# A change to a kernel

A Trainium2 kernel in raw Bass. Each change is traced through the code before it is run; then its result is given, and at the end why.

## The inputs

From the reference program:

~~~python
kernel_name = 'mk_flamingo_gated_d1_seqx_r4_55e778'
~~~

The reference program's inputs, by name, type and shape:

~~~text
x: float32 [4, 512, 512]
itok_BxS_13_99985: int32 [4, 512]
ctx_2048: float32 [4, 512, 512]
g_xattn: float32 [1]
g_ffn: float32 [1]
L0_ffn_gate_w: float32 [1408, 512]
L0_ffn_up_w: float32 [1408, 512]
L0_ffn_down_w: float32 [512, 1408]
L0_ffn_gate_s: float32 [1408]
L0_ffn_up_s: float32 [1408]
L0_ffn_down_s: float32 [512]
~~~

## The kernel

This version passes the check below. Parts that the changes do not touch are left out, as marked.

~~~python
from contextlib import ExitStack
import concourse.bass as bass
from concourse import mybir
from concourse.bass import ds
F32 = mybir.dt.float32
F32R = mybir.dt.float32r
FP16 = mybir.dt.float16
I32 = mybir.dt.int32
U32 = mybir.dt.uint32
U16 = mybir.dt.uint16
ALU = mybir.AluOpType
ACT = mybir.ActivationFunctionType
AX = mybir.AxisListType.X
P = 128
TOKENS = 2048
D = 512
KC = D // P
EXPERTS = 4
VOCAB = 25000
PER_EXPERT = VOCAB // EXPERTS
TILES = TOKENS // P
STEPS = TILES + EXPERTS - 1
CT = TOKENS // P
INTER = 1408
IC = INTER // P
BLOCK = 4
# ... lines 27 to 34 stand in the diff
STATS_AT = 10
PIECES_AT = 2
NORM_AT = 14
PACKED = 15
EPS = 1e-5
PASSES = [(0, 0), (1, 0), (0, 1)]
CTX_WORDS = EXPERTS * KC * 2 * D
# ... lines 42 to 48 stand in the diff
ON_POOL = [(1, 2), (1, 3), (2, 0), (2, 1), (2, 2), (3, 0), (3, 1)]
# ... lines 50 to 58 stand in the diff
    scratch = nc.dram_tensor("x1_rows", [2 * TOKENS + STEPS * P, WIDE], F32).ap()
    ctx_v = ctxT.rearrange("e (c p) f -> e p c f", p=P)
    turned = nc.dram_tensor("turned_rows", [TURNED, QUADS, P, P], F32).ap()
    gu_v = guT.rearrange("(s p h) n -> s h p n", s=2, h=KC)
    dw_v = dwT.rearrange("(c p) h -> c p h", p=P)
    x1_v = scratch[0:TOKENS, :].rearrange("(t p) h -> p t h", p=P)
    with ExitStack() as ctx:
        def sb(name, shape, dt):
            return ctx.enter_context(nc.sbuf_tensor(name, shape, dt))
        def psum(name):
            return ctx.enter_context(nc.psum_tensor(name, [P, D], F32))
# ... lines 70 to 76 stand in the diff
        parts = sb("parts", [P, 4, D], F32R)
        junk = sb("junk", [P, PIECE], FP16)
        rows = sb("rows", [P, ROWS, WIDE], F32)
        xn = sb("xn", [P, D], F32)
        sh = sb("sh", [P, D], F32)
        tmp_base = nc.sbuf_base
        tmp = sb("tmp", [P, D], F32)
        dsb = sb("dsb", [P, D], F32)
        ident = sb("ident", [P, P], F32)
        bn = sb("bn", [P, 2, 6], F32)
        mv = sb("mv", [P, 1 + BLOCK, 2], F32)
        ve = sb("ve", [P, 1 + BLOCK], F32)
        rstd = sb("rstd", [P, 1 + BLOCK], F32)
        half = sb("half", [P, 1], F32)
        gs = sb("gs", [P, 2, IC], F32)
        lo_sums = sb("lo_sums", [P, CHECKS], F32)
        loose = sb("loose", [P, 2], F32)
        flag = sb("flag", [1, 1], I32)
        gg = sb("gg", [P, 2], F32)
        tg = sb("tg", [P, 2], F32)
        gidx = sb("gidx", [P, STEPS], U32)
        sidx = sb("sidx", [P, STEPS], U32)
        tiles = sb("tiles", [1, 2, STEPS], I32)
        packed = sb("packed", [1, 2], I32)
        inow = sb("inow", [P, 1], U32)
        hp = [nc.alloc_sbuf_tensor_at(f"hp{n}", [P, 2, D], F32R, offset=at) for n, at in enumerate(
            (parts_base, parts_base + 2 * D * 4, work_base + IC * 2 * D * 4))]
        spare = work_base + (CTX_WORDS + XBUF_WORDS // 2) * 4
        down_junk = nc.alloc_sbuf_tensor_at("down_junk", [P, D], FP16, offset=tmp_base)
# ... lines 106 to 111 stand in the diff
        ctx_in = nc.alloc_sbuf_tensor_at("ctx_in", [P, EXPERTS, KC, D], F32,
                                         offset=wgu_base + wgu_bytes - ctx_in_bytes)
        route_at = [wgu_base + 3 * 2 * INTER * 4]
        def rt(name, shape, dt):
            count = 1
            for n in shape[1:]:
                count *= n
            at = route_at[0]
            route_at[0] = (at + count * (2 if dt == FP16 else 4) + 31) // 32 * 32
            assert route_at[0] <= wgu_base + wgu_bytes - ctx_in_bytes
            return nc.alloc_sbuf_tensor_at(name, shape, dt, offset=at)
        ids_i = rt("ids_i", [P, CT], I32)
        bound = rt("bound", [P, EXPERTS - 1, CT], I32)
        at_least = rt("at_least", [P, EXPERTS + 1, CT], FP16)
        of = rt("of", [P, EXPERTS, CT], FP16)
        ones_f = rt("ones_f", [P, EXPERTS * CT], FP16)
        seen = rt("seen", [P, 1 + EXPERTS * CT], FP16)
# ... lines 129 to 131 left out
        half_tile = rt("half_tile", [P, 2, EXPERTS], FP16)
        rounded = rt("rounded", [P, EXPERTS], F32)
        gap = rt("gap", [P, EXPERTS], F32)
        pad = rt("pad", [1, EXPERTS], F32)
        pad_end = rt("pad_end", [1, EXPERTS], F32)
        own_rank = rt("own_rank", [P, EXPERTS, CT], F32)
        rank = rt("rank", [P, CT], F32)
        slots = [rt(f"slots{n}", [P, CT], F32) for n in range(EXPERTS - 1)]
# ... lines 140 to 157 left out
        z_ps, y_ps, g_ps, u_ps = bank[0], bank[1], bank[0], bank[1]
        acc_ps = bank[2:6]
        xt_ps, ht_ps = bank[6], bank[7]
        def hslot(c):
            return hp[2 if c == IC - 1 else c % 2]
# ... lines 163 to 170 stand in the diff
            return (bank[0], bank[6])[i]
        def up_ps(i):
            return (bank[1], bank[7])[i]
        def xbuf(b):
            base = CTX_WORDS - XBUF_WORDS * (b % 2)
            return work[:, ds(base, XBUF_WORDS)]
        def xpart(b, u, s):
            base = CTX_WORDS - XBUF_WORDS * (b % 2)
            return work[:, ds(base + (2 * u + s) * D, D)]
        def tile_x(s):
            return parts[:, s, :]
        def tile_h(s):
            return parts[:, 2 + s, :]
# ... lines 184 to 192 stand in the diff
            return work[:, (c * 2 + s) * D:(c * 2 + s + 1) * D]
        names = """ids_in small_in consts route_pe route_sb route_step tables_ready low_ready first_ready
            row_landed w_hi w_lo down_hi down_lo  stored rows_a rows_b
            bn_parts bn_mv var_ready rstd_ready xn_ready xt_done xhi_ready xlo_ready
            bn0_parts bn0_mv var0_ready rstd0_ready xn0_ready xt0_done xhi0_ready xlo0_ready
            z_done y_done silu_ready h_ready ht_done early_index early_row xn_out xq_in xt_ready hhi_ready hlo_ready u_done rows_ready
            scaled gates_ready dsb_ready ctx_hi ctx_lo out_stored  held
            check_landed sums_done checks_done loose_step loose_ready loose_counted flag_ready
            acc_done table_loaded first_half xt_half xhi_half pads token_in pool_ctx_lo""".split()
        S = {n: sem(n) for n in names}
        slot_landed = [sem(f"slot_landed{n}") for n in range(RING)]
        ctx_landed = [sem(f"ctx_landed{e}") for e in range(EXPERTS)]
        down_landed = [sem(f"down_landed{n}") for n in range(4)]
        last_stored = [sem(f"last_stored{t}") for t in range(BLOCK)]
        def hold(eng):
            eng.sem_inc(S["held"])
        block = ctx.enter_context(nc.Block(no_gpsimd_drain=True))
        @block.sync
        def _(sp):
            sp.dma_start(ids_i[:, :], ids).then_inc(S["ids_in"], 16)
            for e in range(2):
                sp.dma_start(ctx_in[:, e], ctx_v[e]).then_inc(ctx_landed[e], 16)
            sp.wait_ge(slot_landed[ring_slot(0)], 16)
            for e in range(2, EXPERTS):
                sp.dma_start(ctx_in[:, e], ctx_v[e]).then_inc(ctx_landed[e], 16)
            for s, src in enumerate((gate_s, up_s)):
                sp.dma_start(gs[:, s, :], src).then_inc(S["small_in"], 16)
            sp.wait_ge(S["table_loaded"], 1)
            for s, src in enumerate((g_x, g_f)):
                sp.dma_start(gg[:, s:s + 1], src.partition_broadcast(P)).then_inc(S["small_in"], 16)
            sp.dma_start(dsb[:, :], down_s.partition_broadcast(P)).then_inc(S["small_in"], 16)
            sp.wait_ge(slot_landed[ring_slot(2)], 16)
            def weight_row(r):
                if r:
                    sp.wait_ge(S["row_landed"], 16 * r)
                sp.dma_start(wraw[:, r, 1, :], gu_v[r // KC, r % KC]).then_inc(S["row_landed"], 16)
            def check_row(c):
                if c:
                    sp.wait_ge(S["check_landed"], 16 * c)
                if c >= 2:
                    sp.wait_ge(S["checks_done"], c)
                sp.dma_start(checked[:, c % 2, :], dw_v[c]).then_inc(S["check_landed"], 16)
            weight_row(0)
            check_row(0)
            check_row(1)
            weight_row(1)
            check_row(2)
            weight_row(2)
            check_row(3)
# ... lines 242 to 251 stand in the diff
                if b == 0:
# ... lines 253 to 279 stand in the diff
                else:
                    sp.wait_ge(S["down_lo"], c - 3)
                sp.dma_start(rows[:, down_slot(c), 0:D], dw_v[c]).then_inc(down_landed[c % 4], 16)
            sp.wait_ge(S["down_lo"], IC)
            for b in range(1, BLOCKS):
                if b > 1:
                    sp.wait_ge(S["out_stored"], 16 * BLOCK * (b - 1))
                load_half(b, 0)
                load_half(b, 1)
                for t in range(BLOCK):
                    turn_rows(AHEAD + BLOCK * (b - 1) + t)
            sp.wait_ge(S["out_stored"], 16 * BLOCK * (BLOCKS - 1))
            for t in range(BLOCK):
                sp.wait_ge(last_stored[t], 16)
        @block.gpsimd
        def _(pool):
            exact = dict(allow_small_or_imprecise_dtypes=True)
            pool.memset(half[:, :], -0.5).then_inc(S["consts"], 1)
            pool.iota(bound[:, :, :], pattern=[[PER_EXPERT, EXPERTS - 1], [0, CT]], base=PER_EXPERT,
# ... lines 299 to 317 left out
            pool.iota(shifts[:, :], pattern=[[2, PACKED]], base=0, channel_multiplier=0)\
                .then_inc(S["consts"], 1)
            pool.memset(ident[:, :], 0.0).then_inc(S["consts"], 1)
            pool.wait_ge(S["consts"], 15)
            pool.affine_select(out=ident[:, :], in_=ident[:, :], compare_op=ALU.not_equal, fill=1.0,
# ... lines 323 to 336 stand in the diff
                    pool.wait_ge(S["ctx_hi"], KC * e + c + 1)
# ... lines 338 to 345 stand in the diff
                pool.tensor_tensor(rstd[:, 0:1], ve[:, 0:1], half[:, :], ALU.pow)\
                    .then_inc(S["rstd_ready"], 1)
            def first_inverse_std():
                pool.wait_ge(S["var0_ready"], BLOCK)
                pool.tensor_tensor(rstd[:, 1:1 + BLOCK], ve[:, 1:1 + BLOCK],
                                   half[:, :].to_broadcast([P, BLOCK]), ALU.pow).then_inc(S["rstd0_ready"], 1)
# ... lines 352 to 360 stand in the diff
            gather(1)
# ... lines 362 to 370 stand in the diff
            inverse_std(2)
            gather(4)
            pool.wait_ge(S["xn_ready"], 3)
            ctx_lo(2, 5)
            inverse_std(3)
            pool.wait_ge(S["early_row"], 16)
            gather(5)
            pool.wait_ge(S["token_in"], 6)
            pool.wait_ge(S["tables_ready"], 3)
# ... lines 380 to 396 stand in the diff
            for b in range(BLOCKS):
                if b + 1 < BLOCKS:
                    for t in range(BLOCK):
                        inverse_std(STEPS + BLOCK * b + t)
                for u in range(BLOCK):
                    n, t = BLOCK * b + u, (u + 2) % BLOCK
                    pool.wait_ge(S["rows_ready"], STEPS + n + 1)
                    if b + 1 < BLOCKS:
                        if n:
                            pool.wait_ge(S["out_stored"], 16 * n)
                        done = S["out_stored"]
# ... lines 408 to 414 stand in the diff
            act.wait_ge(S["consts"], 1)
            act.activation(gg[:, 0:1], half[:, :], ACT.Silu).then_inc(S["table_loaded"], 1)
            def ctx_hi(e, chunks=range(KC)):
                act.wait_ge(ctx_landed[e], 16)
                for c in chunks:
# ... lines 420 to 427 left out
            def turned_hi(k):
                act.wait_ge(S["xt_ready"], k - (ON_PE - 1))
                act.activation(tile_x(0), turned_x(True), ACT.Copy).then_inc(S["xhi_ready"], 1)
            def next_x_hi(b, t):
                act.wait_ge(S["xt_ready"], AHEAD + BLOCK * (b - 1) + t + 1)
# ... lines 433 to 440 left out
            def weight_hi(q):
                act.wait_ge(S["row_landed"], act.snap(16 * (q // 2 + 1)))
                hold(act)
                at = ds(q % 2 * PIECE, PIECE)
                act.activation(wgu[:, ds(q // 2, 1), 0, at], wraw[:, ds(q // 2, 1), 1, at], ACT.Copy)\
                   .then_inc(S["w_hi"], 1)
            def low_half(words):
                return words.bitcast(U16)[:, :, ::2]
            def weight_check(q):
                act.wait_ge(S["sums_done"], act.snap(q + 1))
                hold(act)
                act.activation(junk[:, :], low_half(wraw[:, ds(q // 2, 1), 1, ds(q % 2 * PIECE, PIECE)]),
                               ACT.Abs, accum_out=lo_sums[:, ds(q, 1)]).then_inc(S["sums_done"], 1)
            def down_check(c):
# ... lines 455 to 458 left out
                act.activation(down_junk[:, :], low_half(checked[:, ds(c % 2, 1), :]),
                               ACT.Abs, accum_out=lo_sums[:, ds(c + PIECES, 1)])\
# ... lines 461 to 473 left out
            ctx_hi(2, range(2, KC))
# ... lines 475 to 477 left out
            act.activation(tg[:, :], gg[:, :], ACT.Tanh).then_inc(S["gates_ready"], 1)
            ctx_hi(3)
            def step(k, on_pe=False):
                h_hi(k - 1)
                weight_hi(k - PIECES_AT)
                weight_check(k - PIECES_AT)
                silu(k)
                if on_pe:
                    x_hi(k + 1)
                else:
                    turned_hi(k + 1)
            with act.Fori(PIECES_AT, ON_PE - 1) as k:
                step(k, on_pe=True)
                down_check(k - PIECES_AT)
            with act.Fori(ON_PE - 1, IC + PIECES_AT) as k:
                step(k)
                down_check(k - PIECES_AT)
            for k in range(IC + PIECES_AT, 15):
                step(k)
# ... lines 497 to 502 stand in the diff
            weight_check(15)
            silu(17)
            turned_hi(18)
            h_hi(17)
# ... lines 507 to 511 left out
            def down_hi(c):
                act.wait_ge(down_landed[c % 4], 16 * (c // 4 + 1))
                act.activation(down_w(c, 0), rows[:, down_slot(c), 0:D], ACT.Copy).then_inc(S["down_hi"], 1)
# ... lines 515 to 524 left out
            def end_half(e):
                n = STEPS + IC * (BLOCKS - 1) + IC - 2
                (c, i), part = ends[e], token_half(e % 2)
                act.wait_ge(S["hlo_ready"], n + max(e - 1, 0))
                act.wait_ge(S["z_done"], n + e + 1)
                act.activation(sh[:, part], gate_ps(e % 2)[:, token_half(i)], ACT.Silu,
                               scale=gs[:, 0, c:c + 1]).then_inc(S["silu_ready"], 1)
                act.wait_ge(S["h_ready"], n + e + 1)
                act.activation(hslot(c)[:, 0, token_half(i)], sh[:, part], ACT.Copy)\
                   .then_inc(S["hhi_ready"], 1)
            def mlp_block(b, first=False, last=False):
                for c in range(IC - 2 if last else IC):
                    chunk(b, c, turns=c in TURN_AT and not last)
                    if first:
                        for d in range(3 * c, min(3 * c + 3, IC)):
                            down_hi(d)
            mlp_block(0, first=True)
            with act.Fori(1, BLOCKS - 1) as b:
                mlp_block(b)
            mlp_block(BLOCKS - 1, last=True)
# ... lines 545 to 547 left out
        def _(dve):
# ... lines 549 to 553 left out
            def over_tile(a):
                return a[:, :].unsqueeze(1).to_broadcast([P, STEPS, CT])
            dve.memset(at_least[:, 0, :], 1.0)
            dve.memset(at_least[:, EXPERTS, :], 0.0)
# ... lines 558 to 561 left out
            then(dve.tensor_tensor(at_least[:, 1:EXPERTS, :],
                                   ids_i[:, :].unsqueeze(1).to_broadcast([P, EXPERTS - 1, CT]),
                                   bound[:, :, :], ALU.is_ge))
            dve.tensor_tensor(of[:, :, :], at_least[:, 0:EXPERTS, :], at_least[:, 1:EXPERTS + 1, :],
# ... lines 566 to 569 left out
            count_up, count = bank[2][:, 0:EXPERTS], bank[2][:, EXPERTS:2 * EXPERTS]
# ... lines 571 to 573 left out
            then(dve.tensor_tensor(own_rank[:, :, :], of[:, :, :], bank[3][:, 0:EXPERTS * CT]
                                   .rearrange("p (e c) -> p e c", e=EXPERTS), ALU.mult))
            dve.scalar_tensor_tensor(out=gap[:, :], in0=rounded[:, :], scalar=ROUND, in1=count,
# ... lines 577 to 579 left out
            for e in range(EXPERTS - 1):
# ... lines 581 to 591 left out
            for h in (slice(0, CT // 2), slice(CT // 2, CT)):
                dve.tensor_tensor(is_low[:, :, h],
                                  minus_low[:, h].unsqueeze(1).to_broadcast([P, P, CT // 2]),
# ... lines 595 to 600 left out
            dve.tensor_tensor_scan(pad_end[:, :], at_least[0:1, 0, 0:EXPERTS], pad[:, :], 0.0,
                                   ALU.mult, ALU.add)
            dve.wait_ge(S["route_pe"], 3)
            dve.tensor_copy(gidx[:, 0:1], bank[4][:, 0:1]).then_inc(S["first_ready"], 1)
# ... lines 605 to 614 left out
            def ctx_lo(n_from, n_to):
                for e, c in ON_VECTOR[n_from:n_to]:
                    dve.wait_ge(S["ctx_hi"], KC * e + c + 1)
                    dve.tensor_tensor(ctx_w(e, c, 1), ctx_in[:, e, c, :], ctx_w(e, c, 0).bitcast(F32),
                                      ALU.subtract).then_inc(S["ctx_lo"], 1)
            ctx_lo(0, 1)
            of_slot = bank[5][:, 0:2 * STEPS]
            dve.wait_ge(S["route_pe"], 4)
            dve.tensor_copy(gidx[:, 1:STEPS], of_slot[:, 1:STEPS]).then_inc(S["tables_ready"], 1)
# ... lines 624 to 629 left out
            ctx_lo(1, 3)
            def store_table():
                then(dve.scalar_tensor_tensor(out=empty[:, :], in0=of_slot[:, STEPS:], scalar=0.0,
                                              in1=dump[:, :], op0=ALU.is_equal, op1=ALU.mult))
# ... lines 634 to 644 stand in the diff
                dve.bn_aggr(mv[:, 0, :], bn[:, 0, :]).then_inc(S["bn_mv"], 1)
# ... lines 646 to 660 stand in the diff
            def first_stats(t):
                if t % 2 == 0:
                    dve.wait_ge((S["rows_a"], S["rows_b"])[t // 2], 16)
                dve.bn_stats(bn[:, 1, :], rows[:, row_slot(0, t), 0:D]).then_inc(S["bn0_parts"], 1)
                dve.wait_ge(S["bn0_parts"], t + 1)
                dve.bn_aggr(mv[:, 1 + t, :], bn[:, 1, :]).then_inc(S["bn0_mv"], 1)
                dve.wait_ge(S["bn0_mv"], t + 1)
                dve.tensor_scalar(ve[:, 1 + t:2 + t], mv[:, 1 + t, 1:2], EPS, None, ALU.add)\
                   .then_inc(S["var0_ready"], 1)
            def first_norm(t):
                if t == 0:
                    dve.wait_ge(S["rstd0_ready"], 1)
                elif t < BLOCK - 1:
                    dve.wait_ge(S["xt0_done"], t)
                dve.tensor_scalar((tmp, xn)[t // (BLOCK - 1)][:, :], rows[:, row_slot(0, t), 0:D],
                                  mv[:, 1 + t, 0:1], rstd[:, 1 + t:2 + t],
# ... lines 677 to 686 left out
            def landed(k):
                dve.wait_ge(slot_landed[ring_slot(k)], 16 * (k // RING + 1))
            def hidden(k):
                dve.wait_ge(S["silu_ready"], k + 1)
                dve.tensor_tensor(sh[:, :], z_ps[:, :], sh[:, :], ALU.mult).then_inc(S["h_ready"], 1)
            def h_lo(k):
                dve.wait_ge(S["hhi_ready"], k + 1)
# ... lines 694 to 703 stand in the diff
                dve.wait_ge(S["xlo_ready"], n + ON_PE)
                order = "p (g h b) -> p g h b" if expert else "p (g b h) -> p g h b"
                dve.transpose(turned_x(expert).rearrange("p (h a g) -> p g h a", h=KC, g=QUADS),
                              quarter_rows(expert).rearrange(order, g=QUADS, h=KC))\
                   .then_inc(S["xt_ready"], 1)
            def turned_lo(k):
                dve.wait_ge(S["xhi_ready"], k + 1)
                dve.tensor_tensor(tile_x(1), turned_x(True), tile_x(0).bitcast(F32), ALU.subtract)\
# ... lines 712 to 755 stand in the diff
                    part = slice(i * HALF, (i + 1) * HALF)
                    dve.wait_ge(S[ready], 1)
                    low = dve.tensor_tensor(tile_x(1)[:, part], first_xt(i), tile_x(0)[:, part].bitcast(F32),
# ... lines 759 to 811 stand in the diff
            first_norm(1)
            first_x_lo(0)
            step(16)
            first_x_lo(1)
            h_lo(16)
            turn(18 - ON_PE, True)
# ... lines 818 to 824 left out
            hidden(17)
# ... lines 826 to 834 left out
            hidden(18)
# ... lines 836 to 838 left out
            def weight_lo(c):
                at = slice(c * P, (c + 1) * P)
                dve.tensor_tensor(wgu[:, :, 1, at], wraw[:, :, 1, at], wgu[:, :, 0, at].bitcast(F32),
                                  ALU.subtract).then_inc(S["w_lo"], 1)
            def down_lo(c):
                dve.wait_ge(S["down_hi"], c + 1)
                dve.tensor_tensor(down_w(c, 1), rows[:, down_slot(c), 0:D], down_w(c, 0).bitcast(F32),
                                  ALU.subtract).then_inc(S["down_lo"], 1)
# ... lines 847 to 857 left out
            def end_half(e):
                n = STEPS + IC * (BLOCKS - 1) + IC - 2
                (c, i), part = ends[e], token_half(e % 2)
                dve.wait_ge(S["silu_ready"], n + e + 1)
                dve.wait_ge(S["u_done"], n - STEPS + e + 1)
                dve.scalar_tensor_tensor(out=sh[:, part], in0=up_ps(e % 2)[:, token_half(i)],
                                         scalar=gs[:, 1, c:c + 1], in1=sh[:, part],
                                         op0=ALU.mult, op1=ALU.mult).then_inc(S["h_ready"], 1)
                dve.wait_ge(S["hhi_ready"], n + e + 1)
                dve.tensor_tensor(hslot(c)[:, 1, token_half(i)], sh[:, part],
                                  hslot(c)[:, 0, token_half(i)].bitcast(F32), ALU.subtract)\
                   .then_inc(S["hlo_ready"], 1)
# ... lines 870 to 876 stand in the diff
                dve.wait_ge(S["xn_out"], 16 * n)
                dve.tensor_scalar(xn[:, :], rows[:, ds(row_slot(b, t), 1), 0:D], mv[:, 0, 0:1], rstd[:, 0:1],
                                  ALU.subtract, ALU.mult).then_inc(S["xn_ready"], 1)
            def next_turn(b, t):
                turn(AHEAD + BLOCK * (b - 1) + t, False)
# ... lines 882 to 886 left out
            def scale(b, u):
                n = BLOCK * b + u
                buf = (tmp, xn)[u % 2]
# ... lines 890 to 892 left out
                dve.tensor_tensor(buf[:, :].unsqueeze(1), acc_ps[u][:, :].unsqueeze(1),
                                  dsb[:, :].unsqueeze(1), ALU.mult).then_inc(S["scaled"], 1)
            def add(b, u):
                at = row_slot(b, (u + 2) % BLOCK)
                dve.wait_ge(S["scaled"], BLOCK * (b + 1) + u + 1)
                dve.tensor_tensor(rows[:, ds(at, 1), 0:D], rows[:, ds(at, 1), 0:D],
                                  (tmp, xn)[u % 2][:, :].unsqueeze(1), ALU.add)\
# ... lines 900 to 908 left out
            def mlp_block(b, first=False, last=False):
                for c in range(IC - 2 if last else IC):
                    if c in PREP_AT and not last:
# ... lines 912 to 914 left out
                    if c in TURN_AT and not last:
                        next_turn(b + 1, TURN_AT[c])
                    if c in PREP_AT and not last:
                        next_norm(b + 1, PREP_AT[c])
                    if c in TURN_AT and not last:
                        next_x_lo(b + 1, TURN_AT[c])
                    product(b, c)
                    if first and c + 1 < IC:
                        weight_lo(c + 1)
                    product_lo(b, c)
                    if first:
                        for d in range(3 * c, min(3 * c + 3, IC)):
                            down_lo(d)
                    if first and c == IC - 1:
                        dve.tensor_scalar(dsb[:, :], dsb[:, :], tg[:, 1:2], None, ALU.mult)\
                           .then_inc(S["dsb_ready"], 1)
                    if c == 0 and not first:
# ... lines 932 to 935 left out
            mlp_block(0, first=True)
            with dve.Fori(1, BLOCKS - 1) as b:
                mlp_block(b)
            mlp_block(BLOCKS - 1, last=True)
# ... lines 940 to 946 left out
        def _(pe):
            def per_expert(first):
                return seen[:, first:first + (EXPERTS - 1) * CT + 1:CT].unsqueeze(1).to_broadcast([P, 2, EXPERTS])
            counts = bank[2][:, 0:2 * EXPERTS].rearrange("p (a e) -> p a e", a=2)
# ... lines 951 to 953 left out
            so_far = bank[3][:, 0:EXPERTS * CT]
# ... lines 955 to 972 left out
            def first_turn_x(t):
                pe.wait_ge(S["xn0_ready"], t + 1)
                for c in range(KC):
                    mm = pe.transpose(bank[2 + t][:, c * P:(c + 1) * P],
                                      every_fourth((tmp, xn)[t // (BLOCK - 1)], c), ident[:, :])
                mm.then_inc(S["xt0_done"], 1)
            def turn_x(m):
# ... lines 980 to 982 left out
                for c in range(KC):
                    mm = pe.transpose(xt_ps[:, c * P:(c + 1) * P], xn[:, c * P:(c + 1) * P], ident[:, :])
                mm.then_inc(S["xt_done"], 1)
            def ctx_low_ready(e, c):
                made, sem = (ON_POOL, "pool_ctx_lo") if (e, c) in ON_POOL else (ON_VECTOR, "ctx_lo")
                return S[sem], made.index((e, c)) + 1
            def expert_product(out_ps, part, e, hi_ready, lo_ready, ctx_of=None, half_ready=None):
                last = len(PASSES) * KC - 1
                for n in range(last + 1):
                    (s, w), c = PASSES[n // KC], n % KC
                    if n == 0 and half_ready:
                        pe.wait_ge(*half_ready)
                    if n == (KC // 2 if half_ready else 0):
                        pe.wait_ge(*hi_ready)
                    if n == KC:
                        pe.wait_ge(*lo_ready)
                    if n >= 2 * KC and ctx_of is not None:
                        pe.wait_ge(*ctx_low_ready(ctx_of, c))
                    mm = pe.matmul(out_ps[:, :], part(s)[:, c * P:(c + 1) * P], ctx_w(e, c, w),
                                   start=n == 0, stop=n == last)
                return mm
            def expert(k):
                return pe.value_load(tiles[0:1, 0, ds(k, 1)], min_val=0, max_val=EXPERTS - 1)
            def first_product(k, e=None, ctx_of=None, half_ready=None):
                e = expert(k) if e is None else e
                expert_product(z_ps, tile_x, e, (S["xhi_ready"], k + 1),
                               (S["xlo_ready"], k + 1), ctx_of, half_ready).then_inc(S["z_done"], 1)
            def turn_h(k):
                pe.wait_ge(S["h_ready"], k + 1)
                for c in range(KC):
                    mm = pe.transpose(ht_ps[:, c * P:(c + 1) * P], sh[:, c * P:(c + 1) * P], ident[:, :])
                mm.then_inc(S["ht_done"], 1)
            def second_product(k, tiles_done=1, e=None):
                e = expert(k) if e is None else e
                if not isinstance(k, int) or k:
                    pe.wait_ge(S["rows_ready"], k)
                expert_product(y_ps, tile_h, e, (S["hhi_ready"], k + 1), (S["hlo_ready"], k + 1))\
                    .then_inc(S["y_done"], tiles_done)
            def keep_busy(count):
                for _ in range(count):
# ... lines 1023 to 1025 left out
            for c in range(KC):
                pe.wait_ge(S[("first_half", "xn_ready")[c // 2]], 1)
                mm = pe.transpose((xt_ps, ht_ps)[c // 2][:, c * P:(c + 1) * P], xn[:, c * P:(c + 1) * P], ident[:, :])
# ... lines 1029 to 1038 left out
            def expert_step(k, e=None, e_before=None, ctx_of=None, first=None, turns=False):
# ... lines 1040 to 1043 left out
                if first is not None:
                    first_turn_x(first)
                turn_h(k)
            def experts_at(k):
                by = pe.snap(2 * (k - 1))
                return [pe.snap((word >> by) & (EXPERTS - 1), min_val=0, max_val=EXPERTS - 1)
                        for word in (these, ones_before)]
            for k in range(1, EXPERTS):
                expert_step(k, *experts_at(k), ctx_of=k, turns=True)
            with pe.Fori(EXPERTS, ON_PE - 1) as k:
                expert_step(k, *experts_at(k), turns=True)
            with pe.Fori(ON_PE - 1, 15) as k:
                expert_step(k, *experts_at(k))
            expert_step(15, *experts_at(15), first=0)
            expert_step(16, first=1)
            e_17 = expert(17)
# ... lines 1060 to 1081 left out
            def inner_product(out_ps, b, row, c, passes, tiles=slice(0, BLOCK), lo_ready=None):
                last = len(passes) * KC - 1
                for n in range(last + 1):
                    (w, s), h = passes[n // KC], n % KC
                    if h == 0 and w:
                        pe.wait_ge(S["w_lo"], c + 1)
# ... lines 1088 to 1090 left out
                    moving = xbuf(b).rearrange("p (u s h j) -> p s h u j", u=BLOCK, s=2, h=KC)[:, s, h, tiles]
                    mm = pe.matmul(out_ps[:, tiles.start * P:tiles.stop * P],
                                   wgu[:, row + h, w, c * P:(c + 1) * P], moving,
                                   start=n == 0, stop=n == last)
# ... lines 1095 to 1102 left out
            def down_product(b, c, passes):
                pe.wait_ge(S["hlo_ready"], STEPS + IC * b + c + 1)
                pe.wait_ge(S["down_lo"], c + 1)
# ... lines 1106 to 1109 left out
            def inner_chunk(b, c, passes):
# ... lines 1111 to 1121 left out
                inner_product(u_ps, b, KC, c, passes).then_inc(S["u_done"], 1)
            def last_two_chunks(passes):
                b, n = BLOCKS - 1, STEPS + IC * (BLOCKS - 1) + IC - 2
                def end_half(e):
# ... lines 1126 to 1130 left out
                    inner_product(up_ps(e % 2), b, KC, c, passes, pair).then_inc(S["u_done"], 1)
                pe.wait_ge(S["down_lo"], IC)
# ... lines 1133 to 1195 left out
~~~

## The check

Each version is built for the chip and then run in the instruction-level simulator with its race detector on. The run must end, and the outputs must be finite and agree with the reference within bounds. A version can fail by a data race, a semaphore race, a deadlock, NaN or inf, wrong values, a read of memory that it has not written, or a refusal by the build. The simulator fills memory that was never written with NaN and refuses most reads of bytes that still belong to an earlier tile.

## Change 1, to the kernel above

~~~diff
--- before.py
+++ after.py
@@ -27,8 +27,9 @@
 BLOCKS = TILES // BLOCK
 PIECE = INTER // 2
 PIECES = 2 * KC * 2
-RING = 6
-ROWS = RING + BLOCK
+RING = 8
+NEAR = 6
+ROWS = NEAR + BLOCK
 WIDE = D + 16
 ROUND = 1.5 * 2 ** 30
 CHECKS = PIECES + IC
@@ -42,7 +43,7 @@
 XBUF_WORDS = BLOCK * 2 * D
 PREP_AT = {5: 0, 6: 1, 7: 2, 8: 3}
 TURN_AT = {c + 2: t for c, t in PREP_AT.items()}
-ON_PE = 11
+ON_PE = 7
 AHEAD = STEPS - ON_PE
 TURNED = AHEAD + TILES - BLOCK
 QUADS = 4
@@ -50,9 +51,9 @@
 ON_VECTOR = [(e, c) for e in range(EXPERTS) for c in range(KC) if (e, c) not in ON_POOL]
 HALF = D // 2
 def ring_slot(k):
-    return (k + 4) % RING
+    return (k + 2) % RING
 def row_slot(b, t):
-    return t + RING * ((b + 1) % 2)
+    return t + NEAR * ((b + 1) % 2)
 def down_slot(c):
     return 2 + (c + 3) % 4
 def build(nc, x, ids, ctxT, g_x, g_f, guT, dwT, gate_s, up_s, down_s, out):
@@ -70,7 +71,7 @@
         def sem(name):
             return ctx.enter_context(nc.semaphore(name))
         work_base = (nc.sbuf_base + 31) // 32 * 32
-        work = sb("work", [P, CTX_WORDS + XBUF_WORDS], F32R)
+        work = sb("work", [P, CTX_WORDS + XBUF_WORDS + 2 * (WIDE - D)], F32R)
         wgu_base = nc.sbuf_base
         wgu = sb("wgu", [P, 2 * KC, 2, INTER], F32R)
         parts_base = nc.sbuf_base
@@ -106,6 +107,9 @@
         checked = nc.alloc_sbuf_tensor_at("checked", [P, 2, D], F32, offset=spare)
         xq0 = nc.alloc_sbuf_tensor_at("xq0", [P, D], F32, offset=work_base + (CTX_WORDS + 2 * D) * 4)
         xt0 = nc.alloc_sbuf_tensor_at("xt0", [P, D], F32, offset=work_base + (CTX_WORDS + 3 * D) * 4)
+        xn_q = nc.alloc_sbuf_tensor_at("xn_q", [P, D], F32, offset=work_base + CTX_WORDS * 4)
+        far = nc.alloc_sbuf_tensor_at("far", [P, RING - NEAR, WIDE], F32,
+                                      offset=work_base + (CTX_WORDS + 6 * D) * 4)
         wraw = nc.alloc_sbuf_tensor_at("wraw", [P, 2 * KC, 2, INTER], F32, offset=wgu_base)
         wgu_bytes = 2 * KC * 2 * INTER * 4
         ctx_in_bytes = EXPERTS * KC * D * 4
@@ -163,8 +167,13 @@
         ends = [(IC - 2, 0), (IC - 1, 0), (IC - 2, 1), (IC - 1, 1)]
         def token_half(i):
             return slice(i * D // 2, (i + 1) * D // 2)
-        def token_of(first, last):
-            return rows[:, first:last, D:D + 1].bitcast(U32)
+        def ring_rows(k, count=1):
+            at = ring_slot(k)
+            return rows[:, at:at + count, :] if at < NEAR else far[:, at - NEAR:at - NEAR + count, :]
+        def ring_row(k):
+            return ring_rows(k)[:, 0, 0:D]
+        def token_of(b, t):
+            return rows[:, row_slot(b, t), D:D + 1].bitcast(U32)
         def first_xt(i):
             return (xt_ps, ht_ps)[i][:, i * HALF:(i + 1) * HALF]
         def gate_ps(i):
@@ -184,9 +193,9 @@
         def every_fourth(a, c):
             return a[:, :].rearrange("p (q c) -> p c q", c=KC)[:, c, :]
         def quarter_rows(expert=False):
-            return xq0[:, :] if expert else rows[:, RING - 2, 0:D]
+            return xq0[:, :] if expert else rows[:, NEAR - 2, 0:D]
         def turned_x(expert=False):
-            return xt0[:, :] if expert else rows[:, RING - 1, 0:D]
+            return xt0[:, :] if expert else rows[:, NEAR - 1, 0:D]
         def ctx_w(e, c, s):
             return work[:, ds(e * (KC * 2 * D) + (c * 2 + s) * D, D)]
         def down_w(c, s):
@@ -242,10 +251,6 @@
             sp.wait_ge(S["route_pe"], 4)
             sp.wait_ge(S["tables_ready"], 3)
             weight_row(3)
-            check_row(4)
-            weight_row(4)
-            sp.wait_ge(S["ctx_lo"], len(ON_VECTOR))
-            sp.wait_ge(S["pool_ctx_lo"], len(ON_POOL))
             def load_half(b, half_):
                 t = BLOCK * b + 2 * half_
                 at = row_slot(b, 2 * half_)
@@ -253,27 +258,27 @@
                     sp.wait_ge(S["stored"], 16 * (t + 2 + EXPERTS - 1))
                 sp.dma_start(rows[:, at:at + 2, :], x1_v[:, t:t + 2, :])\
                   .then_inc((S["rows_a"], S["rows_b"])[half_], 16)
-            for r in range(5, 2 * KC):
-                check_row(r)
-                weight_row(r)
-            load_half(0, 0)
-            check_row(8)
-            def turn_rows(n):
+            def turn_rows(n, between=None):
                 sp.wait_ge(S["xn_ready"], n + ON_PE + 1)
                 sp.dma_start(turned[n].rearrange("i p c -> p i c"),
-                             xn[:, :].rearrange("p (i c) -> p i c", i=QUADS)).then_inc(S["xn_out"], 16)
+                             (xn_q if n < AHEAD else xn)[:, :].rearrange("p (i c) -> p i c", i=QUADS))\
+                  .then_inc(S["xn_out"], 16)
+                if between is not None:
+                    check_row(between)
                 sp.wait_ge(S["xn_out"], 16 * (n + 1))
                 if n:
                     sp.wait_ge(S["xt_ready"], n)
                 sp.dma_start(quarter_rows(n < AHEAD),
                              turned[n].rearrange("i (a g) c -> (i a) (g c)", g=QUADS)).then_inc(S["xq_in"], 16)
-            turn_rows(0)
-            load_half(0, 1)
-            check_row(9)
-            turn_rows(1)
-            check_row(10)
-            for n in range(2, AHEAD):
-                turn_rows(n)
+            turn_rows(0, 4)
+            sp.wait_ge(S["ctx_lo"], len(ON_VECTOR))
+            sp.wait_ge(S["pool_ctx_lo"], len(ON_POOL))
+            for n in range(1, AHEAD):
+                turn_rows(n, n + 3 if 2 <= n < IC - 3 else None)
+                if n % 2 == 0 and n <= 8:
+                    weight_row(n // 2 + 3)
+                if n in (5, 7):
+                    load_half(0, (n - 5) // 2)
             for c in range(IC):
                 if c < 4:
                     sp.wait_ge(S["stored"], 16 * (TILES + c))
@@ -323,14 +328,13 @@
                                base=0, pattern=[[-1, P]], channel_multiplier=1).then_inc(S["consts"], 1)
             pool.wait_ge(S["consts"], 16)
             def gather(k):
-                at = ring_slot(k)
                 pool.indirect_dma_start(
-                    rows[:, at, 0:D], None, x, bass.IndirectOffsetOnAxis(ap=gidx[:, k:k + 1], axis=0))\
-                    .then_inc(slot_landed[at], 16)
+                    ring_row(k), None, x, bass.IndirectOffsetOnAxis(ap=gidx[:, k:k + 1], axis=0))\
+                    .then_inc(slot_landed[ring_slot(k)], 16)
             def store(k):
                 pool.indirect_dma_start(
                     scratch, bass.IndirectOffsetOnAxis(ap=sidx[:, k:k + 1], axis=0),
-                    rows[:, ring_slot(k), :], None).then_inc(S["stored"], 16)
+                    ring_rows(k)[:, 0, :], None).then_inc(S["stored"], 16)
             def ctx_lo(n_from, n_to):
                 for n in range(n_from, n_to):
                     e, c = ON_POOL[n]
@@ -338,8 +342,8 @@
                     pool.tensor_tensor(ctx_w(e, c, 1), ctx_in[:, e, c, :], ctx_w(e, c, 0).bitcast(F32),
                                        ALU.subtract).then_inc(S["pool_ctx_lo"], 1)
             def token_in(k, count=1):
-                at = ring_slot(k)
-                pool.tensor_copy(token_of(at, at + count), gidx[:, k:k + count].unsqueeze(2))\
+                pool.tensor_copy(ring_rows(k, count)[:, :, D:D + 1].bitcast(U32),
+                                 gidx[:, k:k + count].unsqueeze(2))\
                     .then_inc(S["token_in"], count)
             def inverse_std(m):
                 pool.wait_ge(S["var_ready"], m + 1)
@@ -352,9 +356,10 @@
             pool.memset(inow[:, 0:1], 0).then_inc(S["early_index"], 1)
             pool.wait_ge(S["early_index"], 1)
             pool.indirect_dma_start(
-                rows[0:16, ring_slot(5), 0:D], None, x,
+                far[0:16, ring_slot(5) - NEAR, 0:D], None, x,
                 bass.IndirectOffsetOnAxis(ap=inow[0:16, 0:1], axis=0)).then_inc(S["early_row"], 16)
-            pool.memset(rows[:, 0:RING, D:WIDE], 0.0).then_inc(S["pads"], 1)
+            pool.memset(rows[:, 0:NEAR, D:WIDE], 0.0).then_inc(S["pads"], 1)
+            pool.memset(far[:, :, D:WIDE], 0.0).then_inc(S["pads"], 1)
             pool.wait_ge(S["first_ready"], 1)
             gather(0)
             pool.wait_ge(S["tables_ready"], 1)
@@ -362,9 +367,9 @@
             inverse_std(0)
             gather(2)
             gather(3)
-            pool.wait_ge(S["pads"], 1)
-            token_in(0, 2)
-            token_in(2, 4)
+            pool.wait_ge(S["pads"], 2)
+            token_in(0, 4)
+            token_in(4, 2)
             inverse_std(1)
             pool.wait_ge(S["xn_ready"], 2)
             ctx_lo(0, 2)
@@ -380,17 +385,20 @@
             pool.wait_ge(S["rows_ready"], 1)
             store(0)
             ctx_lo(5, 7)
+            gather(6)
+            token_in(6)
             for k in range(2, STEPS + 1):
-                if k < ON_PE:
+                if k <= ON_PE - 3:
                     inverse_std(k + 2)
+                if ON_PE - 3 <= k < STEPS - 3:
+                    inverse_std(k + 3)
                 if k == NORM_AT:
                     first_inverse_std()
-                pool.wait_ge(S["stored"], 16 * (k - 1))
-                if k + 4 < STEPS:
-                    gather(k + 4)
-                    token_in(k + 4)
-                if ON_PE - 1 <= k < STEPS - 3:
-                    inverse_std(k + 3)
+                if k + 5 < STEPS:
+                    if k > 2:
+                        pool.wait_ge(S["stored"], 16 * (k - 2))
+                    gather(k + 5)
+                    token_in(k + 5)
                 pool.wait_ge(S["token_in"], k)
                 pool.wait_ge(S["rows_ready"], k)
                 store(k - 1)
@@ -408,7 +416,7 @@
                     else:
                         done = last_stored[t]
                     pool.indirect_dma_start(
-                        out, bass.IndirectOffsetOnAxis(ap=token_of(row_slot(b, t), row_slot(b, t) + 1)[:, 0, :], axis=0),
+                        out, bass.IndirectOffsetOnAxis(ap=token_of(b, t), axis=0),
                         rows[:, row_slot(b, t), 0:D], None).then_inc(done, 16)
         @block.scalar
         def _(act):
@@ -497,6 +505,7 @@
             step(15)
             first_x_hi(0)
             step(16)
+            act.wait_ge(S["stored"], 16 * 14)
             first_x_hi(1)
             h_hi(16)
             weight_hi(15)
@@ -634,11 +643,11 @@
                 dve.scalar_tensor_tensor(out=sidx[:, :], in0=empty[:, :], scalar=-1.0,
                                          in1=of_slot[:, STEPS:], op0=ALU.add, op1=ALU.add)\
                    .then_inc(S["tables_ready"], 1)
-            def stats(m, at):
-                begin_stats(at)
+            def stats(m, row):
+                begin_stats(row)
                 end_stats(m)
-            def begin_stats(at):
-                dve.bn_stats(bn[:, 0, :], rows[:, ds(at, 1), 0:D]).then_inc(S["bn_parts"], 1)
+            def begin_stats(row):
+                dve.bn_stats(bn[:, 0, :], row).then_inc(S["bn_parts"], 1)
             def end_stats(m):
                 dve.wait_ge(S["bn_parts"], m + 1)
                 hold(dve)
@@ -646,15 +655,15 @@
                 dve.wait_ge(S["bn_mv"], m + 1)
                 dve.tensor_scalar(ve[:, 0:1], mv[:, 0, 1:2], EPS, None, ALU.add)\
                    .then_inc(S["var_ready"], 1)
-            def norm(m, at):
+            def norm(m):
                 dve.wait_ge(S["rstd_ready"], m + 1)
-                x_in, x_out = rows[:, at, 0:D], xn[:, :]
+                x_in, x_out = ring_row(m), xn[:, :]
                 if m >= ON_PE:
                     x_in = x_in.rearrange("p (c i b) -> p c i b", c=KC, i=QUADS)
-                    x_out = x_out.rearrange("p (i c b) -> p c i b", c=KC, i=QUADS)
+                    x_out = xn_q[:, :].rearrange("p (i c b) -> p c i b", c=KC, i=QUADS)
                 if m > ON_PE:
                     dve.wait_ge(S["xn_out"], 16 * (m - ON_PE))
-                elif m:
+                elif 0 < m < ON_PE:
                     dve.wait_ge(S["xt_done"], m)
                 dve.tensor_scalar(x_out, x_in, mv[:, 0, 0:1], rstd[:, 0:1],
                                   ALU.subtract, ALU.mult).then_inc(S["xn_ready"], 1)
@@ -694,10 +703,9 @@
                 dve.tensor_tensor(tile_h(1), ht_ps[:, :], tile_h(0).bitcast(F32), ALU.subtract)\
                    .then_inc(S["hlo_ready"], 1)
             def update(k):
-                at = ring_slot(k)
+                row = ring_rows(k)[:, :, 0:D]
                 dve.wait_ge(S["y_done"], k + 1)
-                dve.scalar_tensor_tensor(out=rows[:, ds(at, 1), 0:D], in0=y_ps[:, :].unsqueeze(1),
-                                         scalar=tg[:, 0:1], in1=rows[:, ds(at, 1), 0:D],
+                dve.scalar_tensor_tensor(out=row, in0=y_ps[:, :].unsqueeze(1), scalar=tg[:, 0:1], in1=row,
                                          op0=ALU.mult, op1=ALU.add).then_inc(S["rows_ready"], 1)
             def turn(n, expert):
                 dve.wait_ge(S["xq_in"], 16 * (n + 1))
@@ -712,44 +720,43 @@
                    .then_inc(S["xlo_ready"], 1)
             def step_on_pe(k):
                 h_lo(k - 1)
-                norm(k + 1, ring_slot(k + 1))
+                norm(k + 1)
                 landed(k + 2)
-                stats(k + 2, ring_slot(k + 2))
+                stats(k + 2, ring_rows(k + 2)[:, :, 0:D])
                 hidden(k)
                 x_lo(k + 1)
+                if k == ON_PE - 3:
+                    norm(k + 2)
+                    landed(k + 3)
+                    stats(k + 3, ring_rows(k + 3)[:, :, 0:D])
                 update(k - 1)
             def last_on_pe(k):
                 h_lo(k - 1)
-                norm(k + 1, ring_slot(k + 1))
-                landed(k + 2)
-                stats(k + 2, ring_slot(k + 2))
+                norm(k + 2)
+                landed(k + 3)
+                stats(k + 3, ring_rows(k + 3)[:, :, 0:D])
                 hidden(k)
                 x_lo(k + 1)
-                norm(k + 2, ring_slot(k + 2))
+                norm(k + 3)
                 update(k - 1)
-                landed(k + 3)
-                stats(k + 3, ring_slot(k + 3))
-            def step(k):
+            def step(k, block_row=None):
                 h_lo(k - 1)
-                if k + 2 < STEPS:
-                    norm(k + 2, ring_slot(k + 2))
-                if k + 1 > ON_PE:
-                    turn(k + 1 - ON_PE, True)
-                hidden(k)
-                if k + 1 == ON_PE:
-                    turn(0, True)
+                turn(k + 1 - ON_PE, True)
                 if k + 3 < STEPS:
                     landed(k + 3)
-                    begin_stats(ring_slot(k + 3))
+                    stats(k + 3, ring_rows(k + 3)[:, :, 0:D])
+                hidden(k)
                 turned_lo(k + 1)
                 if k + 3 < STEPS:
-                    end_stats(k + 3)
+                    norm(k + 3)
+                if block_row is not None:
+                    first_stats(block_row)
                 update(k - 1)
             def first_x_halves():
                 dve.wait_ge(S["rstd_ready"], 1)
                 for i, ready in enumerate(("first_half", "xn_ready")):
                     part = slice(i * HALF, (i + 1) * HALF)
-                    dve.tensor_scalar(xn[:, part], rows[:, ring_slot(0), part], mv[:, 0, 0:1], rstd[:, 0:1],
+                    dve.tensor_scalar(xn[:, part], ring_row(0)[:, part], mv[:, 0, 0:1], rstd[:, 0:1],
                                       ALU.subtract, ALU.mult).then_inc(S[ready], 1)
             def first_x_low_halves():
                 for i, ready in enumerate(("xhi_half", "xhi_ready")):
@@ -759,53 +766,49 @@
                                             ALU.subtract)
                 low.then_inc(S["xlo_ready"], 1)
             landed(0)
-            stats(0, ring_slot(0))
+            stats(0, ring_rows(0)[:, :, 0:D])
             store_table()
             first_x_halves()
             ctx_lo(3, 4)
             first_x_low_halves()
             ctx_lo(4, 5)
             landed(1)
-            stats(1, ring_slot(1))
-            norm(1, ring_slot(1))
+            stats(1, ring_rows(1)[:, :, 0:D])
+            norm(1)
             hidden(0)
             landed(2)
-            stats(2, ring_slot(2))
+            stats(2, ring_rows(2)[:, :, 0:D])
             x_lo(1)
             ctx_lo(5, 6)
-            norm(2, ring_slot(2))
+            norm(2)
             h_lo(0)
             hidden(1)
             x_lo(2)
             landed(3)
-            stats(3, ring_slot(3))
+            stats(3, ring_rows(3)[:, :, 0:D])
             dve.wait_ge(S["gates_ready"], 1)
             update(0)
             ctx_lo(6, 7)
-            norm(3, ring_slot(3))
+            norm(3)
             h_lo(1)
             hidden(2)
             x_lo(3)
             landed(4)
-            stats(4, ring_slot(4))
+            stats(4, ring_rows(4)[:, :, 0:D])
             update(1)
-            norm(4, ring_slot(4))
+            norm(4)
             ctx_lo(7, 9)
             h_lo(2)
             hidden(3)
             x_lo(4)
             landed(5)
-            stats(5, ring_slot(5))
+            stats(5, ring_rows(5)[:, :, 0:D])
             update(2)
             for k in range(EXPERTS, ON_PE - 2):
                 step_on_pe(k)
-            first_stats(0)
-            first_stats(1)
             last_on_pe(ON_PE - 2)
-            for k in range(ON_PE - 1, NORM_AT):
-                step(k)
-                if k % 2:
-                    first_stats((k - STATS_AT) // 2 + 2)
+            for k in range(ON_PE - 1, 14):
+                step(k, k - STATS_AT if k >= STATS_AT else None)
             step(14)
             first_norm(0)
             step(15)
@@ -870,7 +873,7 @@
             def next_stats(b, t):
                 if t % 2 == 0:
                     dve.wait_ge((S["rows_a"], S["rows_b"])[t // 2], 16 * (b + 1))
-                stats(STEPS + BLOCK * (b - 1) + t, row_slot(b, t))
+                stats(STEPS + BLOCK * (b - 1) + t, rows[:, ds(row_slot(b, t), 1), 0:D])
             def next_norm(b, t):
                 n = AHEAD + BLOCK * (b - 1) + t
                 dve.wait_ge(S["rstd_ready"], n + ON_PE + 1)
~~~

### Trace

1. Hunks in order.
- Constants: RING 8, NEAR 6, ROWS = 10 as before. ON_PE 7, so AHEAD = 12, TURNED = 24. `ring_slot(k) = (k + 2) % 8`.
- `work` grows by 32 words. New overlays: `xn_q` at CTX_WORDS, `far` at CTX_WORDS + 3072.
- Helpers `ring_rows`, `ring_row`, `token_of`. `quarter_rows` and `turned_x` index by NEAR.
- SP: `turn_rows` sends `xn_q`, check rows go inside it, weight rows 4 to 7 and `load_half(0, ...)` are interleaved.
- Pool: gather, store and `token_in` use near and far rows, two `pads`, a new loop over `stored`, `inverse_std` retimed.
- ACT: `wait_ge(S["stored"], 16 * 14)` before `first_x_hi(1)`.
- DVE: row arguments, `norm` into `xn_q`, steps reordered, block stats at k = 10 to 13.

2. Overlays. CTX_WORDS = 16384. Relative to it: `xn_q` 0..512, `xq0` 1024..1536, `xt0` 1536..2048, `checked` 2048..3072, `far` 3072..4128 (2 × 528 words). `work` holds 4096 + 32 = 4128 words past CTX_WORDS, so `far` ends exactly at its end. The growth is 128 bytes.

3. Ring rows. k = 0..3 take rows 2..5, k = 4, 5 take far 0, 1, and k = 6, 7 take rows 0, 1. `token_in(0, 4)` covers rows 2..5 and `token_in(4, 2)` both far rows, so neither call crosses the boundary. The early row lands in far 1, and `gather(5)` still follows `early_row`. Pads cover both buffers, with `pads` at 2. `token_of(b, t)` yields [P, 1], as the old slice did.

4. Can Pool and DVE block each other? `inverse_std` runs 0..3, then k = 2 gives 4, k = 3 gives 5, k = 4 gives 6 and 7, k = 5 gives 8, and k = 15 gives 18: none skipped. At k = 4, `inverse_std(7)` needs `stats(7)`, which `step_on_pe(4)` issues after `norm(6)`. `norm(6)` needs `xt_done` 6, already implied by `x_lo(5)`. `gather(7)` came at k = 2. At k = 5, `norm(8)` needs `xn_out` 16 and `rstd_ready` 9, and Pool's preceding `store(3)` needs only `update(3)`. At k = 14, `inverse_std(17)` follows `stats(17)` in `step(14)`, and `first_inverse_std` needs the four block stats from steps 10..13. No cycle appears.

5. SP order. `turn_rows(0, 4)` sends `xn_q` at `xn_ready` 8, then `check_row(4)` waits `checks_done` 4. ACT can reach that check at k = 4 using only the PE path (`x_hi(5)`). For n = 7, `check_row(10)` depends on the check at ACT k = 10, which needs `xt_ready` 5 for `turned_hi(11)`, from earlier turns. `weight_row(n // 2 + 3)` follows `xt_ready` n, reached in DVE step n + 5, and is needed at ACT step n + 8. `load_half(0, 0)` comes after `turn(4)` in step 10, before that step's `first_stats(0)`; half 1 follows `turn(6)` in step 12. These progress. Rows 4 to 7 of the weights come after both context-low waits, so `ctx_in` has been consumed.

6. `xn_q` reuse. `norm(m)` for m > 7 waits `xn_out` 16(m - 7), which is the send of m - 1. The first, m = 7, has no earlier user. `turn(n)` waits `xlo_ready` n + 7, so `xt0` has been read by both engines. With the block permutation `(u + 2) % BLOCK`, block 0 tile 2 would take the `xn_q` words, and `turned_hi(18)` comes first in the printed order: it needs `xt_ready` 12, hence the last `xn_out`. The body of `first_x_hi` is left out.

7. Now `stored`. The old loop ran `wait_ge(S["stored"], 16 * (k - 1))` in every trip before `store(k - 1)`. Stores 0..k-2 were thus complete before the next was issued, with at most one in flight. Every threshold on `stored`, on any engine, therefore named one store.

8. The new loop by hand. `store(0)` is issued; k = 2 has no wait and issues `store(1)`. k = 3 waits 16 with stores 0 and 1 both possibly in flight, then issues `gather(8)` into row 2, the row that store 0 reads. k = 8 waits 96 when stores 0..6 (7 × 16 = 112) have been issued, then `gather(13)` overwrites far 1, read by store 5. k = 13 waits 176 with 12 stores issued. From k = 14, `k + 5 < STEPS` fails, so stores 13..18 go out without any wait on `stored`.

9. Does something else order store k-3 ahead of store k-2's increments? `rows_ready` and `token_in` order compute before each store, not one store's completion before the next. Both stores are indirect DMAs on Pool's queue. The Trainium skill's DMA page says that the 16 engines finish independently, each posting its own +1, and that with two DMAs in flight on one semaphore the later one's early increments can fill the earlier one's count. At k = 3, some engines may have given two increments and others none, total 16, with store 0 unfinished.

10. The same count elsewhere. `load_half(0, 0)` waits 80, but `store(5)` is issued after a wait of only 64, so the count can come partly from store 5. ACT's 16 * 14 is meant to free far 1 after store 13, yet stores 14 and 15 can be in flight. SP's `16 * (TILES + c)` matches slots correctly (c = 1 takes row 2, store 16; c = 2 row 3, store 17; c = 3 row 4, store 18), but for c = 0..2 later stores can contribute.

11. Is this discipline visible in the remaining code? `last_stored[t]` is a separate semaphore for each unserialised final store, `slot_landed` and `down_landed` are per slot, and `row_landed`, `check_landed` and `xn_out` wait between DMAs. Only `stored` loses its serialisation. A simulator that treats same-queue completions as ordered would accept it; that is the remaining doubt.

12. Weighing. Slots, overlays, statistics and progress close. The fault is the shared `stored` count, first met at Pool k = 3, where increments of stores 0 and 1 can both meet the wait for 16. The row overwrite is its consequence, so a semaphore race is the forecast, ahead of a data race on ring rows.

Verdict before the run: it fails with a semaphore race (chance of passing: 30 in 100).

### Result

The version failed with a semaphore race.

~~~text
SemaphoreRace: Pool (I-423) waits for semaphore $114 stored >= 16, which can be met by Pool (I-399) (incremented it to 16) and also by Pool (I-418) (incremented it to 32): on hardware the wait may pass after either.
~~~

## Trying a fix

Steps 8 and 9 found it: at k = 3, Pool's I-423, `stored >= 16`, can count increments of I-399, `store(0)`, and I-418, `store(1)`. Waiting for every earlier store before `store(k - 1)`, but after `gather(k + 5)`, also repairs the waits named in step 10.

~~~diff
--- before.py
+++ after.py
@@ -401,4 +401,5 @@
                     token_in(k + 5)
                 pool.wait_ge(S["token_in"], k)
+                pool.wait_ge(S["stored"], 16 * (k - 1))
                 pool.wait_ge(S["rows_ready"], k)
                 store(k - 1)
~~~

Each store now starts after all earlier ones have completed, so every threshold on `stored` names one store, on SP and ACT too. The gather still needs only 16 * (k - 2), so its earlier place is kept. The new wait depends only on stores already issued and adds no cycle. The main risk is a second fault behind the first, in the `far` or `xn_q` overlays or in left-out lines. Chance of passing: 82 in 100.

The patched version passed the check.

The run confirms that one added wait removes the fault at every printed wait on `stored`; the patched version was not run on a chip. It cures with more order than needed: stores never overlap, and Pool's wait for `16 * (k - 2)` before `gather(k + 5)` is already met from k = 3 on. The eight-row ring and the earlier gather stay. Separate semaphores for alternate stores, with the waits recast, would keep two in flight.

## Why change 1 failed

Before the change, `pool.wait_ge(S["stored"], 16 * (k - 1))` stood between `store(k - 2)` and `store(k - 1)`, so each threshold named one store. The change kept the shared semaphore and dropped that order.

The deciding rule is on the Trainium skill's DMA page: two DMAs in flight on one semaphore can fill each other's count.

A chip could be harmed (not run). The 16 engines finish independently, so a count of 16 can be a mixture while `store(0)` still reads row 2. `gather(8)` can then overwrite that row. Both DMAs are on Pool's queue, and within one ring a later packet's write comes after an earlier packet's read. That overwrite therefore needs the store's read and the gather's write of the same bytes to be on different engines. SP's loads of `x1_v` are reads of what the stores write, and this order does not protect them.

The trace in hindsight. The trace's forecast was right. Steps 8 and 9 decided it and hold, as do the counts: 96 against 112 at k = 8, 176 against 12 stores (192) at k = 13, and 80 in `load_half` with `store(5)` issued after 64.

Step 6 inferred from the printed permutation where block 0 tile 2 lies, and rested on the unprinted body of `first_x_hi`. Step 10's reading that the ACT wait frees far 1 rested on the same body. The result settles step 11's doubt for this wait: the checker does not take the increments of `store(0)` and `store(1)` on Pool's queue as ordered. The further waits of step 10 are part of the same fault. The patched version leaves their lines unchanged and makes them sound through the order of the stores.

To carry over. When a change lets a second DMA be issued before the first has completed, check every wait on their shared completion semaphore, on all engines. A threshold below the sum of all issued increments no longer names one DMA, unless the later DMAs are ordered after that wait or after the increments it counts.
